# A change to a kernel

A Trainium2 kernel in raw Bass. Each change is traced through the code before it is run; then its result is given, and at the end why.

## The inputs

From the reference program:

~~~python
kernel_name = 'mk_early_fusion_d1_tok_img768_r4_b605f3'
~~~

The reference program's inputs, by name, type and shape:

~~~text
x: float32 [32, 3, 96, 96]
txt: float32 [32, 128, 192]
L0_tok_ln_gamma: float32 [3840]
L0_tok_ln_beta: float32 [3840]
L0_tok_W: float32 [192, 3840]
L0_tok_b: float32 [192]
L0_attn_w_key: float32 [512, 192]
L0_attn_w_value: float32 [512, 192]
L0_attn_w_query: float32 [512, 192]
L0_attn_w_gate: float32 [8, 192]
L0_attn_w_out: float32 [192, 512]
L0_ffn_norm_w: float32 [192]
L0_ffn_router_w: float32 [8, 192]
L0_ffn_gate_w: float32 [8, 384, 192]
L0_ffn_up_w: float32 [8, 384, 192]
L0_ffn_down_w: float32 [8, 192, 384]
~~~

## The kernel

This version passes the check below. Parts that the changes do not touch are left out, as marked.

~~~python
import itertools
from contextlib import ExitStack
import concourse.bass as bass
from concourse import mybir
ALU = mybir.AluOpType
ACT = mybir.ActivationFunctionType
AX = mybir.AxisListType
F32 = mybir.dt.float32
F32R = mybir.dt.float32r
BF16 = mybir.dt.bfloat16
I32 = mybir.dt.int32
U32 = mybir.dt.uint32
P = 128
B = 32
D = 192
# ... lines 16 to 18 left out
CH = 3
PARTS = 5
PFEAT = 16 * 16 * PARTS * CH
# ... lines 22 to 25 left out
CHUNK = 16
HEAD_S = 3 * CHUNK
CT_TILES = CHUNK // TQ
CHUNKS = -(-SEQ // CHUNK)
NH = 8
DK = 64
SPAD = CHUNKS * CHUNK
NE = 8
DE = 384
FC = DE // P
# ... lines 36 to 39 left out
D2 = D - P
LN_EPS = 1e-5
RMS_EPS = 1e-6
DECAY = 0.95
# ... lines 44 to 62 stand in the diff
TOKENS = B * SEQ
GROUP = 4
LOADS = (0, 1, 2, 4, 8, 12, 16, 20, 24, 28, 32, 36, 40, 41)
XC = D + NE
# ... lines 67 to 76 left out
class Steps:
    def __init__(self, eng, sem):
        self.eng, self.sem, self.base, self.n = eng, sem, 0, 0
    def mark(self, ins):
        self.n += 1
        return ins.then_inc(self.sem, 1)
    def wait(self):
        self.eng.wait_ge(self.sem, self.base + self.n)
    def wait_apart(self):
        self.wait()
        self.eng.nop(nofuse=True)
    def link(self, ins):
        self.mark(ins)
        self.wait()
def build(nc, pixels, bands, text, W, bias, attn_w, par, norm_w, router_w, gu_w, down_w, consts, out):
    with ExitStack() as ctx:
        ctx.enter_context(nc.allow_non_contiguous_dma("small transposed parameters"))
        base0 = nc.sbuf_base + (-nc.sbuf_base) % 64
        top = [base0]
        def at(name, shape, dt, offset):
            return nc.alloc_sbuf_tensor_at(name, shape, dt, offset=offset)
# ... lines 98 to 102 left out
        def sb(name, shape, dt=F32):
# ... lines 104 to 106 left out
            return at(name, shape, dt, room(n))
        def sem(name):
            return ctx.enter_context(nc.semaphore(name))
        r_w = room(NE * 3 * 2 * DE * 4 + NE * FC * 2 * D * 4)
        r_hres = room(TILES * D * 4)
        r_kv = room(2 * 2 * CHUNKS * P * 4)
        r_gh = room(2 * 2 * NH * D * 4)
        imgT = at("imgT", [P, 8, 4, CH, P], F32, r_w)
        band = [at(f"band{i}", [P, CH, 16, 64], F32, r_w + 49152 + 12288 * i) for i in range(2)]
        wraw = at("wraw", [P, WCOLS, D], F32, r_gh)
        aw = at("aw", [P, 3584], F32, r_gh)
# ... lines 118 to 121 left out
        x0 = at("x0", [P, D], F32, r_gh + 14336)
        x0n = at("x0n", [P, D], F32, r_gh + 15104)
        x0T = at("x0T", [DH, 2, SPAD], F32, r_gh + 15872)
        sqjunk = at("sqjunk", [P, CH, 16, 32], BF16, r_gh + 17280 + 1536)
        k0T, v0T = (at(n, [P, 4, SPAD], F32, r_gh + 17280 + 2816 * i) for i, n in enumerate(("k0T", "v0T")))
        r_wd = r_w + NE * 3 * 2 * DE * 4
        wa = at("wa", [P, NE * 3 * 2 * DE], F32R, r_w)
        wa5 = wa[:].rearrange("p (e r w f) -> p e r w f", e=NE, r=3, w=2)
        wd = at("wd", [P, NE * FC * 2 * D], F32R, r_wd)
        wd4 = wd[:].rearrange("p (g h d) -> p g h d", h=2, d=D)
        ring = [at(f"ring{i}", [P, DE], F32, r_gh + 18688 + 1536 * i) for i in range(RING)]
        wcT = at("wcT", [P, 24, 193], F32, r_kv)
# ... lines 134 to 140 stand in the diff
        sm = at("sm", [P, 512], F32, r_gh + 4096)
        arow = [at(f"arow{i}", [P, D], F32, r_gh + 6144 + 768 * i) for i in range(2)]
        crow = [at(f"crow{i}", [P, XC], F32, r_gh + 7680 + 800 * i) for i in range(2)]
        xfd = [at(f"xf{p}", [P, CT_TILES, DROW], F32, r_gh + 9280 + 3136 * p) for p in range(XBUF)]
        r_ffn = r_kv
        xh = [at(f"xh{i}", [P, 2 * P], F32R, r_ffn + 1024 * i) for i in range(2)]
        xl = [at(f"xl{i}", [P, 2 * P], F32R, r_ffn + 2048 + 1024 * i) for i in range(2)]
        sg = [at(f"sg{i}", [P, DE], F32, r_ffn + 4096 + 1536 * i) for i in range(2)]
        hh = [at(f"hh{i}", [P, DE], F32, r_ffn + 7168 + 1536 * i) for i in range(2)]
        hth = [at(f"hth{i}", [P, DE], F32R, r_ffn + 10240 + 1536 * i) for i in range(2)]
        htl = [at(f"htl{i}", [P, DE], F32R, r_ffn + 13312 + 1536 * i) for i in range(2)]
        ysb = [at(f"ysb{i}", [P, D], F32, r_ffn + 16384 + 768 * i) for i in range(2)]
        ylo = [at(f"ylo{i}", [P, D], F32, r_ffn + 17920 + 768 * i) for i in range(2)]
        yall = at("yall", [P, TILES * 2 * D], F32, r_w)
# ... lines 155 to 166 left out
        cst = sb("cst", [P, C_ALL])
        ident = sb("ident", [P, P])
        ltri = sb("ltri", [P, P], BF16)
        onesb = sb("onesb", [P, P], BF16)
        scb = sb("scb", [P, 2, D])
        sumwb, constb = scb[:, 0, :], scb[:, 1, :]
        onesf = sb("onesf", [P, P])
# ... lines 174 to 180 stand in the diff
        rwsc = sb("rwsc", [DH, 2, NE])
        gpick = sb("gpick", [P, CHUNKS, CHUNK])
        gsum = sb("gsum", [P, CHUNKS])
        kgate = sb("kgate", [P, CHUNKS])
# ... lines 185 to 205 left out
        xT = [at("xT0", [DH, 2, 512], F32, r_xT0), at("xT1", [DH, 2, 512], F32, r_gh)]
        tmp = [at(f"tmp{i}", [P, D], F32, r_xT0 + 2048 + 768 * i) for i in range(2)]
        zrow = sb("zrow", [P, DROW])
# ... lines 209 to 218 left out
        bank = [ctx.enter_context(nc.psum_tensor(f"bank{i}", [P, 512], F32)) for i in range(5)]
        pair = ctx.enter_context(nc.psum_tensor("pair", [P, 1024], F32))
        bank += [pair[:, 0:512], pair[:, 512:1024]]
        bank.append(ctx.enter_context(nc.psum_tensor("bank7", [P, 512], F32)))
        pair4 = pair[:].rearrange("p (k w) -> p k w", k=2)[:, :, 0:2 * AC].rearrange("p k (j w) -> p k j w", j=2)
# ... lines 224 to 239 stand in the diff
        s_ptok = sem("patch_tokens")
        s_v0, s_sd0, s_x0n, s_x0t, s_x0T = (sem(n) for n in ("var0", "std0", "x0_norm", "x0T_mm", "x0T_out"))
        s_wqc, s_rw8, s_h1, s_zpad = sem("queries_centred"), sem("router_in"), sem("text_normed"), sem("pads_zeroed")
        s_rsel, s_pick, s_head = sem("selection_ready"), sem("selection_mm"), sem("selection_out")
# ... lines 244 to 268 left out
        y_rows = ydram[0:2 * TOKENS, :].rearrange("(p n k) d -> p n (k d)", n=TILES, k=2)
        out_q = out.rearrange("b (n q) d -> q b n d", q=TQ)
        hres3 = hres.rearrange("p (n d) -> p n d", d=D)
        block = ctx.enter_context(nc.Block())
# ... lines 273 to 279 stand in the diff
            n = (SLOTS - max(ahead) - lo) // 2
            def there(k):
                return "".join(p for p, a in zip(parts, ahead) if 0 <= k + a < SLOTS)
# ... lines 283 to 312 left out
                eng.wait_ge(s_fin, t + n)
                for q in (2 * side, 2 * side + 1):
                    eng.dma_start(out_q[q][:, t:t + n, :], hres3[32 * q:32 * q + 32, t:t + n, :]).then_inc(s_out[side], 16)
# ... lines 316 to 334 stand in the diff
                sp.dma_start(band[i][:], bands[:, 2 + i]).then_inc(s_band[2 + i], 16)
            sp.wait_ge(s_sq, 30)
            sp.wait_ge(s_pat, PTILES)
            sp.dma_start(wd4[:, :, 1, :].bitcast(F32), down_w).then_inc(s_rawd, 16)
            for e in range(NE):
                sp.dma_start(wa5[:, e, 1].bitcast(F32), gu_w[0:P, e]).then_inc(s_rawm[e], 16)
            sp.wait_ge(s_kv, 4 * NH)
            for r in range(2 * NE):
                if r >= RING:
                    sp.wait_ge(s_lo, DOWN_UNITS + 3 * ((r - RING) // 2) + (r - RING) % 2 + 2)
                for half in range(2):
                    sp.dma_start(ring[r % RING][64 * half:64 * half + 64, :], gu_w[P:D, r // 2, r % 2]).then_inc(s_rawr[r % RING], 16)
            sp.dma_start(disp[NE * REGION:NE * REGION + P, :], zrow[:]).then_inc(s_zf, 16)
            sp.wait_ge(s_cnt, 1)
            for e in range(NE):
                n = sp.value_load(cti[0:1, 1, e:e + 1], min_val=0, max_val=TILES * P)
                sp.dma_start(disp[bass.ds(n + e * REGION, P), :], zrow[:]).then_inc(s_zf, 16)
            sp.wait_ge(s_zf, 16 * (NE + 1))
            sp.wait_ge(s_tab, 1)
            for p in range(XBUF):
                for j in range(4):
                    n = len([c for c in range(p, CHUNKS, XBUF) if 4 * c + j < TILES])
                    sp.wait_ge(s_scat[p][j], 32 * n)
            def load_slot(s, b, first=False):
                if not first:
                    sp.wait_ge(s_xst, s - 1)
                    sp.wait_ge(s_dest, s - 1)
                row = sp.value_load(tab[0:1, 0, bass.ds(s, 1)], min_val=0, max_val=NE * REGION)
                sp.dma_start(xs[b][:, 0:D], disp[bass.ds(row, P), 0:D]).then_inc(s_xs[b], 16)
                sp.dma_start(xs[b][:, D:2 * P + 3], disp[bass.ds(row, P), D1:DROW]).then_inc(s_xs[b], 16)
            load_slot(0, 0, True)
            load_slot(1, 1, True)
            with sp.Fori(0, SLOTS // 2 - 1) as i:
# ... lines 368 to 371 left out
            for b in range(2):
                sp.wait_ge(s_ys[b], 16 * ((SLOTS + 1 - b) // 2))
            for g in range(0, len(LOADS) - 1, 2):
                load_results(sp, g)
            store_results(sp, 0)
            for side in range(2):
                sp.wait_ge(s_out[side], 16 * 2 * -(-TILES // GROUP))
# ... lines 379 to 385 stand in the diff
            act.dma_start(nw8[:], norm_w.partition_broadcast(NE)).then_inc(s_rw8, 16)
            square_n = itertools.count(1)
            def square(out, src, k):
# ... lines 389 to 399 left out
                square(sqjunk[:, :, 0:8, 0:16], band[(i + 1) % 2][:, :, 0:8, 16 * j + 8:16 * j + 24], 12 * j + 3 * i + 3)
            def projection(n):
                act.wait_ge(s_k0, n + 1)
# ... lines 403 to 410 stand in the diff
                nc.scalar.activation(of_group(std1, g), of_group(mvt[:, :, 1], g), ACT.Sqrt,
                                     bias=cst[:, C_EPS:C_EPS + 1]).then_inc(s_sd1, 1)
            def add_norm(g):
                act.wait_ge(s_r1, g + 1)
                for t in LN_GROUPS[g]:
                    nc.scalar.activation(hres3[:, t, :], hres3[:, t, :], ACT.Identity, scale=a1[:, t:t + 1],
                                         bias=b1[:, t:t + 1]).then_inc(s_h1, 1)
            for p in range(9):
# ... lines 419 to 426 left out
                if p == 4:
                    act.wait_ge(s_v0, 1)
                    nc.scalar.activation(sx[:, 0:1], mv0[:, 1:2], ACT.Sqrt, bias=cst[:, C_EPS:C_EPS + 1]).then_inc(s_sd0, 1)
# ... lines 430 to 433 left out
            def keys(h):
                act.wait_ge(s_kv, h + 1)
                nc.scalar.copy(keysT[:, :, 3:CHUNKS, CHUNK * seat(h):CHUNK * seat(h) + CHUNK],
                               bank[4 + h % 4][0:DH, 0:2 * (SPAD - HEAD_S)].rearrange("p (m c s) -> p m c s", m=2, s=CHUNK)
# ... lines 438 to 441 left out
            nc.scalar.preload_act_table_set("sigmoid_and_others")
# ... lines 443 to 450 left out
            nc.scalar.preload_act_table_set("sqrt_and_others")
# ... lines 452 to 464 left out
            def rows(c):
# ... lines 466 to 468 left out
                nc.scalar.activation(crow[c % 2][:], bank[7][:, D:D + XC], ACT.Copy,
                                     scale=kgate[:, c:c + 1]).then_inc(s_rows, 1)
# ... lines 471 to 475 left out
            def std2(c):
                act.wait_ge(s_v2, c + 1)
                v = mv2[:, 0:nt(c), 1]
                nc.scalar.activation(sq[:, 0, 0:nt(c)], v, ACT.Sqrt, bias=cst[:, C_EPS:C_EPS + 1])
                nc.scalar.activation(sq[:, 1, 0:nt(c)], v, ACT.Sqrt, scale=1.0 + RMS_EPS,
                                     bias=cst[:, C_EPS + 1:C_EPS + 2]).then_inc(s_sd2, 1)
            def norm2(c):
# ... lines 483 to 487 left out
                nc.scalar.copy(xfd[x][:, 0:n, D + 1:DROW],
                               cst[:, C_DEST + 4 * c:C_DEST + 4 * c + n].unsqueeze(2).to_broadcast([P, n, 2]))
                nc.scalar.copy(xfd[x][:, 0:n, D], idxf[:, 8 * c:8 * c + 2 * n].rearrange("p (j k) -> p j k", k=2)[:, :, 0])
                for j in range(n):
                    nc.scalar.activation(xfd[c % XBUF][:, j, 0:D], hres3[:, 4 * c + j, :], ACT.Identity,
                                         scale=rs[:, c, 1, j:j + 1], bias=bb[:, c, 1, j:j + 1]).then_inc(s_xf, 1)
            def add_norm2(c):
                for j in range(nt(c)):
                    t = hres3[:, 4 * c + j, :]
                    nc.scalar.activation(t, t, ACT.Identity, scale=a2[:, c, j:j + 1],
                                         bias=bb[:, c, 0, j:j + 1]).then_inc(s_upd, 1)
            def high(n):
                if unit(n) is None:
                    if n == 0:
                        act.wait_ge(s_rawd, 16)
                    g = slice(6 * n, 6 * n + 6)
                    ins = nc.scalar.copy(wd4[:, g, 0, :], wd4[:, g, 1, :].bitcast(F32))
                else:
                    e, k = unit(n)
                    if k == 0:
                        act.wait_ge(s_rawm[e], 16)
                        ins = nc.scalar.activation(wa5[:, e, 0], wa5[:, e, 1].bitcast(F32), ACT.Copy, scale=nwab[:, 0:1])
                    else:
                        r = 2 * e + k - 1
                        act.wait_ge(s_rawr[r % RING], 32 * (r // RING + 1))
                        ins = nc.scalar.activation(wa5[:, e, 2, k - 1], ring[r % RING][:], ACT.Copy, scale=nwab[:, 1:2])
                ins.then_inc(s_hi, 1)
            act.wait_ge(s_kgr, 1)
            rows(0)
            rows(1)
            for c in range(CHUNKS):
# ... lines 519 to 530 left out
                if c + 2 < CHUNKS:
                    rows(c + 2)
# ... lines 533 to 541 left out
            nc.scalar.preload_act_table_set("silu_and_others")
            def step(k, b, parts="xsht"):
# ... lines 544 to 546 left out
                if "s" in parts:
                    act.wait_ge(s_gu, k + 2)
                    nc.scalar.activation(sg[1 - b][:], bank[2 * (1 - b)][:, 0:DE], ACT.Silu).then_inc(s_sg, 1)
                if "h" in parts:
                    act.wait_ge(s_ht, k + 1)
                    nc.scalar.copy(hth[b][:], bank[4][:, 0:DE]).then_inc(s_hth, 1)
# ... lines 553 to 565 left out
        def _(pool):
            pool.memset(onesf[:], 1.0).then_inc(s_pool, 1)
            pool.memset(ident[:], 0.0).then_inc(s_pool, 1)
# ... lines 569 to 571 left out
            pool.affine_select(out=ident[:], in_=ident[:], compare_op=ALU.not_equal, fill=1.0, base=0,
                               pattern=[[-1, P]], channel_multiplier=1)
            pool.affine_select(out=ltri[:], in_=ltri[:], compare_op=ALU.is_gt, fill=0.0, base=0,
                               pattern=[[1, P]], channel_multiplier=-1).then_inc(s_cons, 1)
# ... lines 576 to 593 left out
            with pool.Fori(0, SLOTS // 2) as i:
                for b in range(2):
                    store(2 * i + b, b)
            if SLOTS % 2:
# ... lines 598 to 628 stand in the diff
            for m in range(2):
                ins = pe.transpose(bank[7][0:DH, NE * m:NE * m + NE], rw8[:, DH * m:DH * m + DH], ident[0:NE, 0:NE])
            ins.then_inc(s_spread, 1)
            def project(dst, w, hp, a, b):
                for m in range(2):
                    ins = pe.matmul(dst, w[:, m, P * hp:P * hp + P], x0T[:, m, a:b], start=(m == 0), stop=(m == 1))
# ... lines 635 to 650 left out
            def head_kv(which, hp):
                for m in range(2):
                    for o in range(2):
                        ins = pe.matmul(bank[4 + 2 * which + o][0:DH, 192 * m:192 * m + 192].rearrange(
                                            "p (c f) -> p c f", c=3)[:, :, CHUNK * hp:CHUNK * hp + CHUNK],
# ... lines 656 to 659 left out
            def turn(c, half):
                tiles = range(4 * c + 2 * half, 4 * c + min(nt(c), 2 * half + 2))
                pe.wait_ge(s_h1, 1 + max(NORMED.index(t) for t in tiles))
                if c or half:
                    pe.wait_ge(s_xT, 2 * c + half)
                for jj, t in enumerate(tiles):
                    for m in range(2):
# ... lines 667 to 673 stand in the diff
                ins = pe.transpose(bank[2][0:DH, P * m:P * m + P], x0n[:, DH * m:DH * m + DH], ident[:])
            ins.then_inc(s_x0t, 1)
            patch(7)
            pe.wait_ge(s_attw, 16)
# ... lines 678 to 683 left out
            patch(8)
# ... lines 685 to 690 left out
            def pick(tiles):
                a, n = tiles[0], len(tiles)
                pe.matmul(x0sel[:, :, a:a + n, :], onesf[:, 0:DH], selr[:, 1, a:a + n].unsqueeze(1).to_broadcast([P, 2, n, TQ]),
# ... lines 694 to 724 left out
            def rows(c):
                if c:
                    pe.wait_ge(s_rows, 2 * c)
                for k in range(4):
                    pe.transpose(bank[7][:, DH * k:DH * k + DH], (keysT, valsT)[k // 2][:, k % 2, c, :], ident[0:DH, 0:DH])
# ... lines 730 to 762 left out
            rows(0)
            scores(0)
            rows(1)
            pe.wait_ge(s_st0, 1)
            for c in range(CHUNKS):
# ... lines 768 to 795 left out
                if c + 2 < CHUNKS:
                    rows(c + 2)
# ... lines 798 to 811 left out
            def step(k, b, parts="xght"):
                if "x" in parts:
# ... lines 814 to 816 left out
                    for m in range(2):
                        ins = pe.transpose(bank[5][:, P * m:P * m + P], xs[b][:, P * m:P * m + P], ident[:])
                    ins.then_inc(s_xst, 1)
                if "g" in parts:
# ... lines 821 to 823 left out
                    for which in range(2):
                        high, low, rest = (wa[:, bass.ds(e * (6 * DE) + 2 * DE * r + DE * which, DE)] for r in range(3))
                        acc = bank[2 * o + which][:, 0:DE]
# ... lines 827 to 832 left out
                if "h" in parts:
# ... lines 834 to 836 left out
                    for c in range(FC):
                        ins = pe.transpose(bank[4][:, P * c:P * c + P], hh[b][:, P * c:P * c + P], ident[:])
# ... lines 839 to 853 left out
                    if not isinstance(k, int) or k + 3 < TAB:
                        pe.reg_load(gate_reg[1 - b], tab[0:1, 1, bass.ds(k + 3, 1)])
            pipeline(pe, step, "xght", (2, 1, 0, -1))
# ... lines 857 to 887 stand in the diff
            st.link(v.tensor_scalar(rwm[:], rwm[:], 1.0 / D, None, ALU.mult))
            v.tensor_scalar(rw8[:], rw8[:], rwm[:], None, ALU.subtract).then_inc(s_router, 1)
            st.mark(v.memset(eb[:], 0.0))
            st.link(v.memset(smask[:], 1.0))
            st.mark(v.memset(smask[:, :, 0:1], 0.0))
            st.mark(v.memset(top8[:], 0.0))
            st.mark(v.memset(rs[:], 1.0))
            st.mark(v.memset(mv0[:], 1.0))
            st.mark(v.memset(mvt[:, 3:5, :], 1.0))
            for i in range(2):
                st.mark(v.memset(nst[i][:], 0.0))
            st.mark(v.memset(ecs[:], 0.0))
            v.memset(x0T[:], 0.0).then_inc(s_zpad, 1)
            st.wait()
            v.wait_ge(s_spread, 2)
            st.mark(v.tensor_copy(scb[:].rearrange("p k d -> p (k d)"), bank[4][:, 0:2 * D]))
            router = bank[7][0:DH, 0:2 * NE].rearrange("p (m e) -> p m e", m=2)
# ... lines 905 to 910 stand in the diff
                i, j = p // 3, p % 3
                acc = bank[PATCH_BANK[p % 4]]
                v.wait_ge(s_sq, 4 * min(p + 1, 3) + 3 * max(0, p - 2))
                st.link(v.tensor_reduce(var, sc[:, j, 3 * i + 1:3 * i + 5], AX.X, ALU.add))
                st.link(v.tensor_scalar(var, var, 1.0 / PFEAT, LN_EPS, ALU.mult, ALU.add))
                v.wait_ge(s_pat, p + 1)
                st.link(v.tensor_scalar(mean, acc[:, D:D + 1], -1.0 / PFEAT, None, ALU.mult))
                st.link(v.tensor_tensor(q, mean, mean, ALU.mult))
                v.tensor_tensor(sd2[:, 16 + p:17 + p], var, q, ALU.subtract).then_inc(s_pv, 1)
                t = tmp[p % 2]
                v.scalar_tensor_tensor(out=t[:], in0=sumwb, scalar=mean, in1=acc[:, 0:D],
                                       op0=ALU.mult, op1=ALU.add).then_inc(s_patout, 1)
            def patch_norm(p):
# ... lines 924 to 928 left out
                for q4 in range(4):
                    tt = GRID * (3 * (q4 // 2) + i) + 3 * (q4 % 2) + j
                    a, o = 32 * q4, 32 * (tt % TQ)
                    ins = v.scalar_tensor_tensor(out=hres3[o:o + 32, tt // TQ, :], in0=t[a:a + 32, :],
                                                 scalar=inv[a:a + 32, :], in1=constb[a:a + 32, :],
                                                 op0=ALU.mult, op1=ALU.add)
                ins.then_inc(s_ptok, 1)
            def bn1(tiles, at):
                for t in tiles:
                    st.mark(v.bn_stats(stats[:, t - at, :], hres3[:, t, :]))
                st.wait_apart()
                for t in tiles:
                    ins = v.bn_aggr(mvt[:, t, :], stats[:, t - at, :])
# ... lines 942 to 946 left out
            def scale1(g):
                v.wait_ge(s_sd1, g + 1)
                std, inv, den, a, b, decayed, tok = (of_group(x, g) for x in (
                    std1, rstd1, den1, a1, b1, aD, cst[:, C_TOK:C_TOK + TILES]))
                st.wait()
                st.link(v.reciprocal(inv, std))
                ins = v.scalar_tensor_tensor(out=b, in0=of_group(mvt[:, :, 0], g), scalar=-1.0, in1=inv, op0=ALU.mult, op1=ALU.mult)
                if g < 4:
                    st.mark(ins)
                else:
                    st.link(ins)
                    shape = [P, 7, TQ] if g == 4 else [P, 2, 2, TQ]
                    sel = cst[:, C_SEL:C_SEL + TQ].unsqueeze(1)
                    if g == 5:
                        sel = sel.unsqueeze(1)
                    st.mark(v.tensor_tensor(of_group(selr[:, 0], g), sel.to_broadcast(shape),
                                            inv.unsqueeze(g - 2).to_broadcast(shape), ALU.mult))
                    v.tensor_tensor(of_group(selr[:, 1], g), sel.to_broadcast(shape),
                                    b.unsqueeze(g - 2).to_broadcast(shape), ALU.mult).then_inc(s_rsel, 1)
                v.tensor_scalar(a, inv, 1.0, None, ALU.add).then_inc(s_r1, 1)
                st.link(v.tensor_scalar(den, std, 1.0, None, ALU.add))
                st.link(v.reciprocal(den, den))
                st.mark(v.tensor_tensor(decayed, den, tok, ALU.mult))
            for p in range(9):
                if p > 5:
                    patch_norm(p - 1)
                if p == 8:
                    v.wait_ge(s_ptok, 8)
                    st.mark(v.bn_stats(stats[:, 7, :], hres3[:, 7, :]))
# ... lines 976 to 982 left out
                if p == 4:
                    v.wait_ge(s_x0, 16 * 4)
                    st.mark(v.bn_stats(stats2[:, 0, :], x0[:]))
# ... lines 986 to 988 left out
                    st.link(v.tensor_reduce(wqm[:], wq, AX.X, ALU.add))
                    st.link(v.tensor_scalar(wqm[:], wqm[:], 1.0 / D, None, ALU.mult))
                    v.tensor_tensor(wq, wq, wqm[:].unsqueeze(2).to_broadcast([P, 4, D]), ALU.subtract).then_inc(s_wqc, 1)
                if p == 5:
# ... lines 993 to 995 left out
                    v.tensor_scalar(x0n[:], x0[:], mv0[:, 0:1], sx[:, 2:3], ALU.subtract, ALU.mult).then_inc(s_x0n, 1)
# ... lines 997 to 1007 left out
            for t in (3, 4, 8):
                st.mark(v.bn_stats(stats[:, t, :], hres3[:, t, :]))
# ... lines 1010 to 1014 left out
            def vals(h):
                v.wait_ge(s_kv, NH + h + 1)
                v.tensor_copy(valsT[:, :, 3:CHUNKS, CHUNK * seat(h):CHUNK * seat(h) + CHUNK],
                              bank[4 + h % 4][0:DH, 0:2 * (SPAD - HEAD_S)].rearrange("p (m c s) -> p m c s", m=2, s=CHUNK)
# ... lines 1019 to 1028 left out
            st.link(v.tensor_tensor(gpick[:], bank[3][:, 0:SPAD].rearrange("p (c s) -> p c s", s=CHUNK),
                                    cst[:, C_PICK:C_PICK + CHUNK].unsqueeze(1).to_broadcast([P, CHUNKS, CHUNK]), ALU.mult))
            v.tensor_reduce(gsum[:], gpick[:], AX.X, ALU.add).then_inc(s_gs, 1)
# ... lines 1032 to 1034 left out
            v.tensor_tensor(kgate[:], kgate[:], cst[:, C_KEY:C_KEY + CHUNKS], ALU.mult).then_inc(s_kgr, 1)
# ... lines 1036 to 1041 left out
            st.wait()
            def mask(c):
                w = P * nt(c)
                v.wait_ge(s_sc, c + 1)
                v.tensor_tensor(sm[:, 0:w].rearrange("p (t b) -> p t b", b=B),
                                bank[0][:, 0:w].rearrange("p (t b) -> p t b", b=B),
                                cst[:, C_MASK:C_MASK + TQ * nt(c)].unsqueeze(2).to_broadcast([P, TQ * nt(c), B]),
                                ALU.mult).then_inc(s_sm, 1)
            def residual(c):
                for j in range(nt(c)):
# ... lines 1052 to 1054 left out
                    v.scalar_tensor_tensor(out=hres3[:, n, :], in0=pair4[:, j // 2, j % 2, 0:D], scalar=aD[:, n:n + 1],
                                           in1=hres3[:, n, :], op0=ALU.mult, op1=ALU.add).then_inc(s_h2, 1)
            def sums(c):
                a, b = -(-nt(c) // 2), min(2, nt(c))
                zz = z[:, 0:nt(c), :].rearrange("p (k j) e -> p k j e", k=a)
                st.link(v.tensor_tensor(zz, pair4[:, 0:a, 0:b, D:XC],
                                        aD[:, 4 * c:4 * c + nt(c)].rearrange("p (k j) -> p k j", k=a).unsqueeze(3)
                                        .to_broadcast([P, a, b, NE]), ALU.mult))
                v.tensor_tensor(zz, pair4[:, 0:a, 0:b, XC:AC], zz, ALU.add).then_inc(s_z, 1)
            def stats_2(c):
                v.wait_ge(s_h2, 4 * c + nt(c))
                for j in range(nt(c)):
                    st.mark(v.bn_stats(stats2[:, j, :], hres3[:, 4 * c + j, :]))
# ... lines 1068 to 1071 left out
            def picks(c):
                n = nt(c)
                v.wait_ge(s_z, c + 1)
                if c:
                    st.mark(v.tensor_copy(eb[:, :, 0], ecs[:, :, 4]))
                v.nop(nofuse=True)
                t8 = top8[:, 32 * c:32 * c + 8 * n].rearrange("p (j e) -> p j e", e=8)
                for j in range(n):
                    st.mark(v.max(t8[:, j, :], z[:, j, :]))
                st.wait_apart()
                for j in range(n):
                    st.mark(v.max_index(i8[:, j, :], t8[:, j, :], z[:, j, :]))
                st.wait()
# ... lines 1085 to 1087 left out
                st.link(v.tensor_tensor(ohv.rearrange("p (a e) -> p a e", e=NE),
                                        cst[:, C_EXP:C_EXP + NE].unsqueeze(1).to_broadcast([P, 2 * n, NE]),
                                        fi.unsqueeze(2).to_broadcast([P, 2 * n, NE]), ALU.is_equal))
                o4 = ohv.rearrange("p (j k e) -> p j k e", k=2, e=NE)
                st.link(v.tensor_tensor(eb[:, :, 1:1 + n].rearrange("p e j -> p j e"), o4[:, :, 0, :], o4[:, :, 1, :], ALU.add))
                v.tensor_tensor_scan(ecs[:].rearrange("p e j -> p (e j)"), smask[:].rearrange("p e j -> p (e j)"),
                                     eb[:].rearrange("p e j -> p (e j)"), 0.0, ALU.mult, ALU.add).then_inc(s_e, 1)
                v.wait_ge(s_e, c + 1)
            def places(c):
# ... lines 1097 to 1100 left out
                st.link(v.tensor_tensor(ohm[:, 0:16 * n].rearrange("p (j k e) -> p j k e", k=2, e=NE),
                                        oh[:, 0:16 * n].rearrange("p (j k e) -> p j k e", k=2, e=NE),
                                        bank[6][:, RK:RK + NE * n].rearrange("p (e j) -> p j e", e=NE).unsqueeze(2)
                                        .to_broadcast([P, n, 2, NE]), ALU.mult))
                st.link(v.tensor_reduce(rk, ohm[:, 0:16 * n].rearrange("p (a e) -> p a e", e=NE), AX.X, ALU.add))
# ... lines 1106 to 1108 left out
                v.scalar_tensor_tensor(out=posu[x][:, 0:2 * n], in0=fi, scalar=float(REGION), in1=rk,
                                       op0=ALU.mult, op1=ALU.add).then_inc(s_pos, 1)
            def scale2(c):
# ... lines 1112 to 1114 left out
                st.mark(v.tensor_scalar(a2[:, c, 0:n], rs[:, c, 0, 0:n], 1.0, None, ALU.add))
                v.scalar_tensor_tensor(out=bb[:, c, :, 0:n], in0=mv2[:, 0:n, 0].unsqueeze(1).to_broadcast([P, 2, n]),
                                       scalar=-1.0, in1=rs[:, c, :, 0:n], op0=ALU.mult, op1=ALU.mult).then_inc(s_s2, 1)
                v.wait_ge(s_s2, c + 1)
            def low(n):
# ... lines 1120 to 1123 left out
                else:
                    e, k = unit(n)
                    if k == 0:
                        raw = wa5[:, e, 1]
                        ins = v.scalar_tensor_tensor(out=raw, in0=raw.bitcast(F32), scalar=nwab[:, 0:1],
                                                     in1=wa5[:, e, 0].bitcast(F32), op0=ALU.mult, op1=ALU.subtract)
                    else:
                        both = wa5[64:P, e, 2, k - 1, :]
                        ins = v.scalar_tensor_tensor(out=both, in0=ring[(2 * e + k - 1) % RING][64:P, :], scalar=nwab[64:P, 1:2],
                                                     in1=both.bitcast(F32), op0=ALU.mult, op1=ALU.subtract)
# ... lines 1134 to 1150 left out
            st.mark(v.memset(one, 1.0))
            st.mark(v.tensor_scalar(cnt, bank[6][:, RK + 64:RK + 64 + NE], float(P - 1), None, ALU.add))
            v.tensor_copy(cti[:, 1, :], bank[6][:, RK + 64:RK + 64 + NE]).then_inc(s_cnt, 1)
            st.wait()
# ... lines 1155 to 1157 left out
            st.link(v.tensor_tensor_scan(cum, one, til, 0.0, ALU.mult, ALU.add))
            st.link(v.tensor_tensor(fst, cum, til, ALU.subtract))
            sl = cst[:, C_SLOT:C_SLOT + TAB]
            past = tabf[:]
            st.link(v.tensor_tensor(past, sl.unsqueeze(2).to_broadcast([P, TAB, NE]),
                                    cum.unsqueeze(1).to_broadcast([P, TAB, NE]), ALU.is_ge))
            st.link(v.tensor_reduce(slotf[:, 0, :], past, AX.X, ALU.add))
            st.link(v.tensor_tensor(past, past, til.unsqueeze(1).to_broadcast([P, TAB, NE]), ALU.mult))
            st.link(v.tensor_reduce(slotf[:, 1, :], past, AX.X, ALU.add))
            st.link(v.tensor_tensor(slotf[:, 1, :], sl, slotf[:, 1, :], ALU.subtract))
            st.link(v.tensor_scalar(slotf[:, 2, :], slotf[:, 0, :], float(REGION // P), None, ALU.mult))
            st.link(v.tensor_tensor(slotf[:, 1, :], slotf[:, 1, :], slotf[:, 2, :], ALU.add))
            st.link(v.tensor_scalar(slotf[:, 1, :], slotf[:, 1, :], float(P), float(NE * REGION), ALU.mult, ALU.min))
            st.link(v.tensor_scalar(slotf[:, 0, :], slotf[:, 0, :], float(NE - 1), None, ALU.min))
            st.mark(v.tensor_copy(tab[:, 0, :], slotf[:, 1, :]))
            v.tensor_copy(tab[:, 1, :], slotf[:, 0, :]).then_inc(s_tab, 1)
            st.wait()
            t4 = top8[:].rearrange("p (c j e) -> p c j e", j=4, e=8)
            t3 = top8[:, 0:8 * TILES].rearrange("p (n e) -> p n e", e=8)
            st.link(v.tensor_tensor(t4, t4, rs[:, :, 1, :].unsqueeze(3).to_broadcast([P, CHUNKS, 4, 8]), ALU.mult))
            st.link(v.tensor_copy(esum[:], t3[:, :, 0]))
            v.tensor_tensor(t3, t3, esum[:].unsqueeze(2).to_broadcast([P, TILES, 8]), ALU.subtract).then_inc(s_w, 1)
            v.wait_ge(s_exp, 1)
            st.link(v.tensor_reduce(esum[:], t3, AX.X, ALU.add))
            st.link(v.reciprocal(esum[:], esum[:]))
            st.link(v.tensor_tensor(wts[:].rearrange("p (n k) -> p n k", k=2), t3[:, :, 0:2],
                                    esum[:].unsqueeze(2).to_broadcast([P, TILES, 2]), ALU.mult))
            def step(k, b, parts="xght"):
                if "x" in parts:
                    v.wait_ge(s_xst, k + 3)
                    v.scalar_tensor_tensor(out=dest[:, bass.ds(k + 2, 1)], in0=xs[b][:, 2 * P:2 * P + 1],
                                           scalar=slotf[:, 0, bass.ds(k + 2, 1)],
                                           in1=xs[b][:, 2 * P + 1 + b:2 * P + 2 + b],
                                           op0=ALU.not_equal, op1=ALU.add).then_inc(s_dest, 1)
                    v.wait_ge(s_xh, k + 3)
                    v.tensor_tensor(xl[b][:], bank[5][:, 0:2 * P], xh[b][:].bitcast(F32), ALU.subtract).then_inc(s_xlo, 1)
                if "g" in parts:
                    o = 1 - b
                    v.wait_ge(s_sg, k + 2)
                    v.tensor_tensor(hh[o][:], sg[o][:], bank[2 * o + 1][:, 0:DE], ALU.mult).then_inc(s_hh, 1)
                if "h" in parts:
                    v.wait_ge(s_hth, k + 1)
                    v.tensor_tensor(htl[b][:], bank[4][:, 0:DE], hth[b][:].bitcast(F32), ALU.subtract).then_inc(s_htl, 1)
                if "t" in parts:
# ... lines 1202 to 1205 left out
                    v.tensor_tensor(ysb[o][:], bank[6 + o][:, 0:D], ylo[o][:], ALU.add).then_inc(s_y, 1)
            pipeline(v, step, "xght", (2, 1, 0, -1), peel=2)
            v.wait_ge(s_upd, TILES)
            for n in range(TILES):
                if n % 2 == 0:
                    pair = range(n, min(n + 2, TILES))
                    for a in pair:
                        if a in LOADS:
                            v.wait_ge(s_yg[LOADS.index(a)], 16)
                    for k in range(2):
                        for a in pair:
                            t, y = hres[:, D * a:D * (a + 1)], yall[:, 2 * D * a + D * k:2 * D * a + D * k + D]
                            ins = v.scalar_tensor_tensor(out=t, in0=y, scalar=wts[:, 2 * a + k:2 * a + k + 1], in1=t,
                                                         op0=ALU.mult, op1=ALU.add)
                            if k:
                                ins.then_inc(s_fin, 1)
                            else:
                                st.mark(ins)
                        st.wait()
_INS = ['x', 'txt', 'L0_tok_ln_gamma', 'L0_tok_ln_beta', 'L0_tok_W', 'L0_tok_b', 'L0_attn_w_key', 'L0_attn_w_value',
        'L0_attn_w_query', 'L0_attn_w_gate', 'L0_attn_w_out', 'L0_ffn_norm_w', 'L0_ffn_router_w', 'L0_ffn_gate_w',
        'L0_ffn_up_w', 'L0_ffn_down_w']
def shape_constants():
    import numpy as np
    c = np.zeros((P, C_ALL), np.float64)
    p = np.arange(P)
    step = p % CHUNK
    for k in range(CHUNKS):
        c[:, C_KEY + k] = WRITE * DECAY ** (-1.0 - (CHUNK * k + step))
# ... lines 1235 to 1245 stand in the diff
    c[:, C_PAD] = 2 * (TOKENS + p)
# ... lines 1247 to 1253 stand in the diff
def lay_out(inputs):
    import numpy as np
    x, txt = inputs["x"], inputs["txt"]
    quads = np.zeros((TQ, B, CH, 64, 64), np.float32)
# ... lines 1258 to 1261 left out
    quads = quads.reshape(P, CH, 64, 64)
    def pieces(f):
        g = f.reshape(-1, 16, 16, PARTS * CH)
        cols = []
        for dr in range(-1, 3):
            y = 8 * ((dr + 1) % 2)
            for s in range(2):
                part = (1 if s == 0 else 3) if dr <= 0 else (4 if s == 0 else 2)
                for c in range(CH):
                    cols.append(g[:, y:y + 8, :, CH * part + c])
            if dr in (0, 1):
                for c in range(CH):
                    cols.append(np.roll(g[:, 8 * dr:8 * dr + 8, :, c], 8, axis=2))
        return np.ascontiguousarray(np.stack(cols).transpose(3, 2, 0, 1).reshape(P, WCOLS, -1))
    heads = np.zeros((P, 3584), np.float32)
    for k, name in enumerate(("L0_attn_w_key", "L0_attn_w_value")):
        heads[:DH, 1024 * k:1024 * k + 1024] = inputs[name].T.reshape(2, DH, 512).transpose(1, 0, 2).reshape(DH, 1024)
    for k, w in enumerate((inputs["L0_attn_w_query"], inputs["L0_attn_w_out"].T)):
        heads[:, 2048 + 768 * k:2816 + 768 * k] = w.reshape(4, P, D).transpose(1, 0, 2).reshape(P, 768)
# ... lines 1281 to 1290 stand in the diff
        "text": txt.reshape(B, TILES - PTILES, TQ, D).transpose(2, 0, 1, 3).reshape(P, TILES - PTILES, D),
        "patch_w": pieces(inputs["L0_tok_W"]),
        "patch_b": inputs["L0_tok_b"][None],
        "attn_w": heads,
        "params": small,
        "norm_w": inputs["L0_ffn_norm_w"],
        "router_w": inputs["L0_ffn_router_w"],
        "gate_up_w": np.stack([inputs["L0_ffn_gate_w"], inputs["L0_ffn_up_w"]]).transpose(3, 1, 0, 2),
        "down_w": inputs["L0_ffn_down_w"].reshape(NE, D, FC, P).transpose(3, 0, 2, 1).reshape(P, NE * FC, D),
        "consts": shape_constants(),
    }
def kernel(**inputs):
    import numpy as np
# ... lines 1304 to 1307 left out
    laid = lay_out({name: np.asarray(inputs[name]) for name in _INS})
    for name in laid:
        a = np.ascontiguousarray(laid[name])
# ... lines 1311 to 1316 left out
~~~

## The check

Each version is built for the chip and then run in the instruction-level simulator with its race detector on. The run must end, and the outputs must be finite and agree with the reference within bounds. A version can fail by a data race, a semaphore race, a deadlock, NaN or inf, wrong values, a read of memory that it has not written, or a refusal by the build. The simulator fills memory that was never written with NaN and refuses most reads of bytes that still belong to an earlier tile.

## Change 1, to the kernel above

~~~diff
--- before.py
+++ after.py
@@ -44,19 +44,19 @@
 WRITE = 0.1
 C_KEY, C_TOK = 0, CHUNKS
 C_MASK = C_TOK + TILES
-C_STAT = C_MASK + CHUNK
-C_EXP = C_STAT + 24
+C_EXP = C_MASK + CHUNK
 C_SLOT = C_EXP + NE
 C_DEST = C_SLOT + TAB
 C_PAD = C_DEST + TILES
 C_EPS = C_PAD + 2
 C_SEL = C_EPS + 2
 C_PICK = C_SEL + TQ
-C_ONE = C_PICK + CHUNK
-C_ALL = C_ONE + 2
+C_ALL = C_PICK + CHUNK
 WCOLS = 30
+WPIECE = (0, 6, 15, 24, 30)
 Q_GATE, Q_NORM, Q_GB = 0, 2 * P, 2 * P + 2
-Q_ALL = Q_GB + 2 * WCOLS
+Q_STAT = Q_GB + 2 * WCOLS
+Q_ALL = Q_STAT + 24
 EARLY = (0, 1, 2, 5, 6)
 LATE = (3, 4, 7, 8)
 DROW = D + 3
@@ -134,7 +134,8 @@
         rw8 = at("rw8", [NE, D], F32, r_kv + 18560)
         nw8 = at("nw8", [NE, D], F32, r_kv + 19328)
         biasr = at("biasr", [1, D], F32, r_kv + 20096)
-        rowsb = at("rowsb", [2, 2, D], F32, r_kv + 20864)
+        red = at("red", [P, 2, D], F32, r_kv + 20864)
+        prod = at("prod", [P, WCOLS, D], F32, r_w + NE * 3 * 2 * DE * 4)
         keysT = at("keysT", [DH, 2, CHUNKS, P], F32, r_kv)
         valsT = at("valsT", [DH, 2, CHUNKS, P], F32, r_kv + 2 * CHUNKS * P * 4)
         hres = at("hres", [P, TILES * D], F32, r_hres)
@@ -174,7 +175,7 @@
         qpar = sb("qpar", [P, Q_ALL])
         wgR = qpar[0:DH, Q_GATE:Q_NORM].rearrange("p (m f) -> p m f", m=2)
         nwab = qpar[:, Q_NORM:Q_GB]
-        gb = qpar[:, Q_GB:Q_ALL].rearrange("p (c k) -> p c k", k=2)
+        gb = qpar[:, Q_GB:Q_STAT].rearrange("p (c k) -> p c k", k=2)
         selr = sb("selr", [P, 2, PTILES + 3, TQ])
         wqm = sb("wqm", [P, 4])
         rwm = sb("rwm", [NE, 1])
@@ -224,16 +225,17 @@
         RK = 2 * AC
         s_attw, s_cst, s_par, s_bias, s_txt, s_x0 = (sem(n) for n in (
             "attn_weights_in", "consts_in", "params_in", "bias_in", "text_in", "batch0_in"))
-        s_wraw = [sem(f"patch_weights_in{i}") for i in range(2)]
-        s_img = [sem(f"pixels_in{i}") for i in range(4)]
+        s_wraw = [sem(f"patch_weights_in{i}") for i in range(4)]
+        s_img = [sem(f"pixels_in{i}") for i in range(6)]
         s_band = [sem(f"band_in{i}") for i in range(4)]
         s_rawd, s_rawm = sem("raw_down_in"), [sem(f"raw_main_in{e}") for e in range(NE)]
         s_rawr = [sem(f"raw_rest_in{i}") for i in range(RING)]
         s_pool = sem("pool_steps")
         s_dve, s_act = sem("dve_steps"), sem("act_steps")
         s_cons = sem("pool_constants")
-        s_wprep, s_row, s_rowm, s_spread, s_rowout = (sem(n) for n in (
-            "patch_weights_ready", "row_mm", "rows_masked", "row_spread", "row_out"))
+        s_wprep, s_prod, s_red, s_spread = (sem(n) for n in (
+            "patch_weights_ready", "beta_products", "rows_reduced", "row_spread"))
+        s_zrow = sem("zeros_ready")
         s_router = sem("router_centred")
         s_sq = sem("squares")
         s_pat, s_patout, s_pv, s_psd = sem("patch_mm"), sem("patch_read"), sem("patch_var"), sem("patch_std")
@@ -273,7 +275,7 @@
         def seat(h):
             return NH // 2 * (h % 2) + h // 2
         def wcol(dr):
-            return 6 * (dr + 1) + (0, 0, 3, 6)[dr + 1]
+            return WPIECE[dr + 1]
         def pipeline(eng, step, parts, ahead, peel=0):
             first, last = -max(ahead), SLOTS - 1 - min(ahead)
             lo = -min(ahead) + (-min(ahead)) % 2 + peel
@@ -316,19 +318,29 @@
         head_bank = (bank[0][:, 0:4 * HEAD_S], bank[2][:, P:P + 4 * HEAD_S])
         @block.sync
         def _(sp):
-            for i in range(2):
-                sp.dma_start(wraw[:, 15 * i:15 * i + 15, :], W[:, 15 * i:15 * i + 15, :]).then_inc(s_wraw[i], 16)
-            for i in range(2):
-                sp.dma_start(imgT[:, 2 * i:2 * i + 2], pixels[:, 2 * i:2 * i + 2]).then_inc(s_img[i], 16)
+            def weights_in(i):
+                a, b = WPIECE[i], WPIECE[i + 1]
+                sp.dma_start(wraw[:, a:b, :], W[:, a:b, :]).then_inc(s_wraw[i], 16)
+            def pixels_in(i, rows, cols):
+                sp.dma_start(imgT[:, rows, cols], pixels[:, rows, cols]).then_inc(s_img[i], 16)
+            sp.dma_start(qpar[:], par).then_inc(s_par, 16)
+            weights_in(0)
+            weights_in(1)
+            pixels_in(0, slice(0, 2), slice(0, 2))
+            weights_in(2)
+            pixels_in(1, slice(2, 4), slice(0, 2))
+            weights_in(3)
+            pixels_in(2, slice(0, 4), 2)
             for i in range(2):
                 sp.dma_start(band[i][:], bands[:, i]).then_inc(s_band[i], 16)
-            sp.dma_start(imgT[:, 4:6], pixels[:, 4:6]).then_inc(s_img[2], 16)
+            pixels_in(3, slice(0, 4), 3)
+            pixels_in(4, slice(4, 6), slice(0, 4))
             sp.dma_start(hres3[:, PTILES:TILES, :], text).then_inc(s_txt, 16)
-            sp.wait_ge(s_wprep, 1)
-            sp.wait_ge(s_row, 1)
+            sp.wait_ge(s_wprep, 4)
+            sp.wait_ge(s_prod, WCOLS)
             for q in range(TQ):
                 sp.dma_start(x0[32 * q:32 * q + 32, :], text[32 * q]).then_inc(s_x0, 16)
-            sp.dma_start(imgT[:, 6:8], pixels[:, 6:8]).then_inc(s_img[3], 16)
+            pixels_in(5, slice(6, 8), slice(0, 4))
             sp.dma_start(aw[:], attn_w).then_inc(s_attw, 16)
             for i in range(2):
                 sp.wait_ge(s_sq, 12 + 9 * i)
@@ -379,7 +391,6 @@
         @block.scalar
         def _(act):
             steps = Steps(act, s_act)
-            act.dma_start(qpar[:], par).then_inc(s_par, 16)
             act.dma_start(cst[:], consts).then_inc(s_cst, 16)
             act.dma_start(biasr[:], bias).then_inc(s_bias, 16)
             act.dma_start(rw8[:], router_w).then_inc(s_rw8, 16)
@@ -403,8 +414,14 @@
                 to = (k0T, v0T)[n // 2]
                 nc.scalar.copy(to[:, 2 * (n % 2):2 * (n % 2) + 2, HEAD_S:SPAD],
                                bank[PROJ_BANK[n]][:, 0:2 * (SPAD - HEAD_S)].rearrange("p (k s) -> p k s", k=2)).then_inc(s_k0out, 1)
-            act.wait_ge(s_wprep, 1)
-            act.wait_ge(s_row, 1)
+            nc.scalar.preload_act_table_set("sqrt_and_others")
+            act.wait_ge(s_par, 16)
+            for k in range(WCOLS):
+                if k in WPIECE:
+                    act.wait_ge(s_wraw[WPIECE.index(k)], 16)
+                nc.scalar.activation(prod[:, k, :], wraw[:, k, :], ACT.Copy, scale=gb[:, k, 1:2]).then_inc(s_prod, 1)
+            act.wait_ge(s_prod, WCOLS)
+            act.wait_ge(s_wprep, 4)
             squares(0)
             def std_text(g):
                 act.wait_ge(s_v1, g + 1)
@@ -598,31 +615,25 @@
                 store(SLOTS - 1, 0)
         @block.tensor
         def _(pe):
-            pe.wait_ge(s_par, 16)
-            for k in range(WCOLS):
-                if k % 15 == 0:
-                    pe.wait_ge(s_wraw[k // 15], 16)
-                pe.matmul(bank[4][0:2, 0:D], gb[:, k, :], wraw[:, k, :], start=(k == 0), stop=False)
-            pe.wait_ge(s_cst, 16)
-            pe.wait_ge(s_bias, 16)
-            pe.matmul(bank[4][0:2, 0:D], cst[0:1, C_ONE:C_ONE + 2], biasr[:], start=False, stop=True).then_inc(s_row, 1)
             def patch(p):
                 i, j = p // 3, p % 3
-                if p == 0:
-                    pe.wait_ge(s_wprep, 1)
-                    pe.wait_ge(s_img[0], 16)
-                if j == 0:
-                    pe.wait_ge(s_img[i + 1], 16)
+                if p:
+                    pe.wait_ge(s_img[1 + j if i == 0 else 3 + i], 16)
                 if p >= 4:
                     pe.wait_ge(s_patout, p - 3)
                 for k in range(24):
                     dr, s, c = k // 6, k // 3 % 2, k % 3
+                    if p == 0 and k % 6 == 0:
+                        pe.wait_ge(s_wprep, dr + 1)
+                        if k % 12 == 0:
+                            pe.wait_ge(s_img[k // 12], 16)
                     ins = pe.matmul(bank[PATCH_BANK[p % 4]][:, 0:193], imgT[:, 2 * i + dr, j + s, c, :], wcT[:, k, :],
                                     start=(k == 0), stop=(k == 23))
                 ins.then_inc(s_pat, 1)
             patch(0)
-            pe.wait_ge(s_rowm, 1)
-            pe.matmul(bank[4][:, 0:2 * D], onesf[0:2, :], rowsb[:].rearrange("p k d -> p (k d)"), start=True, stop=True
+            patch(1)
+            pe.wait_ge(s_red, 2)
+            pe.matmul(bank[4][:, 0:2 * D], onesf[:], red[:].rearrange("p k d -> p (k d)"), start=True, stop=True
                       ).then_inc(s_spread, 1)
             pe.wait_ge(s_cons, 1)
             pe.wait_ge(s_router, 1)
@@ -667,7 +678,7 @@
                         ins = pe.transpose(bank[1][0:DH, 256 * m + P * jj:256 * m + P * jj + P],
                                            hres3[:, t, DH * m:DH * m + DH], ident[:])
                 ins.then_inc(s_t, 1)
-            for p in range(1, 7):
+            for p in range(2, 7):
                 patch(p)
             pe.wait_ge(s_x0n, 1)
             for m in range(2):
@@ -857,31 +868,33 @@
         @block.vector
         def _(v):
             st = Steps(v, s_dve)
-            v.wait_ge(s_cst, 16)
-            st.mark(v.tensor_copy(wcT[:, :, D:D + 1], cst[:, C_STAT:C_STAT + 24].unsqueeze(2)))
             v.wait_ge(s_par, 16)
+            st.mark(v.tensor_copy(wcT[:, :, D:D + 1], qpar[:, Q_STAT:Q_ALL].unsqueeze(2)))
             for dr in range(-1, 3):
-                if dr in (-1, 1):
-                    v.wait_ge(s_wraw[(dr + 1) // 2], 16)
+                v.wait_ge(s_wraw[dr + 1], 16)
                 k, w = 6 * (dr + 1), wcol(dr)
-                st.mark(v.tensor_tensor(wcT[:, k:k + 6, 0:D], wraw[:, w:w + 6, :],
-                                        gb[:, w:w + 6, 0].unsqueeze(2).to_broadcast([P, 6, D]), ALU.mult))
+                ins = v.tensor_tensor(wcT[:, k:k + 6, 0:D], wraw[:, w:w + 6, :],
+                                      gb[:, w:w + 6, 0].unsqueeze(2).to_broadcast([P, 6, D]), ALU.mult)
                 if dr in (0, 1):
-                    st.wait()
+                    st.link(ins)
                     for s in range(2):
                         a = 64 * (1 - s)
                         for c in range(CH):
                             dst = wcT[a:a + 64, k + 3 * s + c, 0:D]
-                            st.mark(v.scalar_tensor_tensor(out=dst, in0=wraw[a:a + 64, w + 6 + c, :],
-                                                           scalar=gb[a:a + 64, w + 6 + c, 0:1], in1=dst,
-                                                           op0=ALU.mult, op1=ALU.add))
-            st.wait()
-            v.memset(zrow[:], 0.0).then_inc(s_wprep, 1)
-            v.wait_ge(s_wprep, 1)
-            v.wait_ge(s_cons, 1)
-            v.wait_ge(s_row, 1)
-            v.tensor_tensor(rowsb[:], bank[4][0:2, 0:D].unsqueeze(1).to_broadcast([2, 2, D]),
-                            ident[0:2, 0:2].unsqueeze(2).to_broadcast([2, 2, D]), ALU.mult).then_inc(s_rowm, 1)
+                            ins = v.scalar_tensor_tensor(out=dst, in0=wraw[a:a + 64, w + 6 + c, :],
+                                                         scalar=gb[a:a + 64, w + 6 + c, 0:1], in1=dst,
+                                                         op0=ALU.mult, op1=ALU.add)
+                            if s == 0 or c < CH - 1:
+                                st.mark(ins)
+                    st.wait()
+                ins.then_inc(s_wprep, 1)
+            v.wait_ge(s_wprep, 4)
+            v.tensor_reduce(red[:, 0, :], wcT[:, :, 0:D].rearrange("p k d -> p d k"), AX.X, ALU.add).then_inc(s_red, 1)
+            v.wait_ge(s_prod, WCOLS)
+            st.link(v.tensor_reduce(red[:, 1, :], prod[:].rearrange("p k d -> p d k"), AX.X, ALU.add))
+            v.wait_ge(s_bias, 16)
+            v.tensor_tensor(red[0:1, 1, :], red[0:1, 1, :], biasr[:], ALU.add).then_inc(s_red, 1)
+            v.memset(zrow[:], 0.0).then_inc(s_zrow, 1)
             v.wait_ge(s_rw8, 32)
             st.link(v.tensor_tensor(rw8[:], rw8[:], nw8[:], ALU.mult))
             st.link(v.tensor_reduce(rwm[:], rw8[:], AX.X, ALU.add))
@@ -905,6 +918,8 @@
             for i in range(2):
                 st.mark(v.tensor_copy(nst[i][:, :, XC:AC], router))
             v.tensor_copy(rwsc[:], router).then_inc(s_ns, 1)
+            v.wait_ge(s_zrow, 1)
+            v.wait_ge(s_cst, 16)
             st.link(v.tensor_copy(zrow[:, D + 1:DROW], cst[:, C_PAD:C_PAD + 2]))
             mean, var, q = (sd2[:, 25 + k:26 + k] for k in range(3))
             def patch_out(p):
@@ -1235,11 +1250,6 @@
     for n in range(TILES):
         c[:, C_TOK + n] = DECAY ** (TQ * n + p // B)
     c[:, C_MASK:C_MASK + CHUNK] = step[:, None] < np.arange(CHUNK)[None]
-    right = p >= 64
-    for k in range(24):
-        dr, s = k // 6 - 1, k // 3 % 2
-        inner = (right if s == 0 else ~right) if dr in (0, 1) else np.zeros(P, bool)
-        c[:, C_STAT + k] = 1.0 + inner
     c[:, C_EXP:C_EXP + NE] = np.arange(NE)
     c[:, C_SLOT:C_SLOT + TAB] = np.arange(TAB)
     c[:, C_DEST:C_DEST + TILES] = 2 * (np.arange(TILES)[None] + TILES * p[:, None])
@@ -1247,7 +1257,6 @@
     c[:, C_PAD + 1] = 2 * (TOKENS + P + p)
     c[:, C_SEL:C_SEL + TQ] = p[:, None] == B * np.arange(TQ)[None]
     c[:, C_PICK:C_PICK + CHUNK] = step[:, None] == np.arange(CHUNK)[None]
-    c[0, C_ONE + 1] = 1.0
     c[:, C_EPS] = LN_EPS
     c[:, C_EPS + 1] = RMS_EPS * LN_EPS
     return c.astype(np.float32)
@@ -1281,10 +1290,14 @@
     small = np.zeros((P, Q_ALL), np.float32)
     small[:DH, Q_GATE:Q_NORM] = np.repeat(inputs["L0_attn_w_gate"].reshape(4, 2, D).transpose(1, 0, 2).reshape(NH, D).T.reshape(2, DH, NH), CHUNK, axis=2
                                           ).transpose(1, 0, 2).reshape(DH, 2 * P)
+    right = np.arange(P) >= 64
+    for k in range(24):
+        dr, s = k // 6 - 1, k // 3 % 2
+        small[:, Q_STAT + k] = 1.0 + (dr in (0, 1)) * (right if s == 0 else ~right)
     small[:, Q_NORM] = inputs["L0_ffn_norm_w"][:P]
     small[:, Q_NORM + 1] = np.tile(inputs["L0_ffn_norm_w"][P:], 2)
-    small[:, Q_GB::2] = pieces(inputs["L0_tok_ln_gamma"][None])[:, :, 0]
-    small[:, Q_GB + 1::2] = pieces(inputs["L0_tok_ln_beta"][None])[:, :, 0]
+    small[:, Q_GB:Q_STAT:2] = pieces(inputs["L0_tok_ln_gamma"][None])[:, :, 0]
+    small[:, Q_GB + 1:Q_STAT:2] = pieces(inputs["L0_tok_ln_beta"][None])[:, :, 0]
     return {
         "pixels": quads.reshape(P, CH, 8, 8, 4, 16).transpose(5, 3, 2, 4, 1, 0).reshape(P, 8, 4, CH, P),
         "bands": quads.reshape(P, CH, 4, 16, 64).transpose(0, 2, 1, 3, 4),
~~~

### Trace

1. Hunks in order.
- Constants: C_STAT and C_ONE leave `cst`. Q_STAT joins `qpar`, and `WPIECE = (0, 6, 15, 24, 30)` is new.
- Buffers: `rowsb` [2,2,D] becomes `red` [P,2,D] at r_kv+20864. `prod` [P,30,192] is new at r_w+73728. `gb` ends at Q_STAT.
- Semaphores: 4 `s_wraw`, 6 `s_img`. `s_prod`, `s_red` and `s_zrow` are new; `s_row`, `s_rowm` and `s_rowout` go.
- `wcol` returns WPIECE.
- SP: weights and pixels are loaded in finer pieces, `qpar` moves to SP, and the x0 gate is `s_wprep` 4 and `s_prod` 30.
- ACT: the qpar DMA goes; 30 scaled copies into `prod` are added.
- PE: the row matmuls and the `s_rowm` wait go. patch(0) is gated per piece, patch(1) comes earlier, and the spread matmul contracts all 128 partitions of `onesf` and `red`.
- DVE: `s_wprep` counts per piece. Reductions into `red` replace the masking, and the waits on `s_cons`, `s_row` and the early `s_cst` go.
- Host: the STAT fill moves to `small`.

2. Space. LOADS ends at 41, the tile count, so SEQ = 164, CHUNKS = 11 and r_kv holds 4*11*128*4 = 22528 bytes. `wcT` ends at 18528, `biasr` occupies 20096..20864 and `red` 20864..22400. It fits. `imgT` takes r_w+0..49152 and the bands reach 73728. `prod` takes 73728..96768, inside `wd`. Disjoint from both neighbours.

3. Does the raw load of `wd4[:, :, 1, :]` overwrite `prod` while it is read? SP first does `sp.wait_ge(s_pat, PTILES)`. The ninth patch follows `pe.wait_ge(s_red, 2)` on PE, and the second `s_red` follows `st.link(v.tensor_reduce(red[:, 1, :], prod...` on DVE. That chain orders it.

4. `wcol` for dr = -1, 0, 1, 2. The old values were 0, 6+0=6, 12+3=15 and 18+6=24; WPIECE gives 0, 6, 15, 24. Same columns. Piece widths 6, 9, 9, 6 match the w+6+c extras at dr 0 and 1.

5. Pixels. patch(0) reads rows 0..3, columns 0..1: k=0 waits `s_img[0]` (rows 0..1) and k=12 waits `s_img[1]` (rows 2..3). patch(1) needs columns 1 and 2, and `s_img[1 + j]` = `s_img[2]` brings column 2. patch(2) takes `s_img[3]`. Patch 4 waits `s_img[4]` for rows 4..5, and patch 8 waits `s_img[5]` for rows 6..7. All covered.

6. `s_wprep`. dr=-1: the tensor_tensor increments. dr=0: `st.link(ins)` waits for the product and the earlier marks, then six half-partition adds run, five marked and the sixth carrying `s_wprep`. dr=1 is alike, and dr=2 increments on its product. The total is 4. Does PE at `s_wprep` 1 see column D, whose tensor_copy is only marked? The copy precedes the dr=-1 product on DVE, and the Trainium skill's tensor-engine page calls VectorE's queue strict FIFO; the copy's mark is not itself waited for by PE. The passing `patch_norm` publishes four writes with one increment on its last instruction, so the same convention is already in use here.

7. Arithmetic. Summing `wcT` over k and all partitions takes each extra column from partitions 64..127 for s=0 and 0..63 for s=1. Which three columns serve which half follows the same `w + 6 + c` for both s, so each extra column enters once in total, as in the old row matmul. Beta takes all 30 columns through `prod`. Bias is added on partition 0 only, then a sum over partitions. `scb` receives the same quantities.

8. `wraw` reuse by x0 at r_gh+14336. Readers are now DVE (`s_wprep` 4) and ACT (`s_prod` 30), and SP waits for both. Closed. ACT's 30 increments come from waits on `s_wraw` at k = 0, 6, 15, 24, the right pieces.

9. Removed waits. PE lost `s_par`, `s_wraw`, `s_cst`, `s_bias` and `s_rowm`. DVE lost `v.wait_ge(s_cons, 1)` before the masking, and the first `s_cst` wait moved later.
- `qpar`: PE follows DVE's `s_par` through `s_wprep`.
- `biasr`: DVE waits `s_bias` just before the add.
- `cst`: DVE waits `s_cst` before `zrow[:, D + 1:DROW]`, and the printed ACT Sqrt reads of `cst` follow later DVE increments. The `square` body is not printed.

10. `onesf`: who orders its write before the new matmul? The writer is Pool: `pool.memset(onesf[:], 1.0).then_inc(s_pool, 1)`. The reader is `pe.matmul(bank[4][:, 0:2 * D], onesf[:], red...`. In the old code PE waited `s_rowm`, whose DVE producer came after `v.wait_ge(s_cons, 1)`. `s_cons` is incremented by a later Pool instruction, so a path from Pool to PE existed.

11. The new path. PE's waits before the matmul are `s_wprep` 1..4, `s_img[0..2]` and `s_red` 2. `s_wprep` comes from DVE after `s_par` and `s_wraw`. `s_red` comes from DVE after `s_wprep`, `s_prod` and `s_bias`. `s_prod` comes from ACT after `s_par` and `s_wraw`. The others are DMA completions whose SP and ACT issues precede any Pool dependence: SP issues weights 0..3 and images 0..2 with no wait ahead of them. No edge leads from Pool. `pe.wait_ge(s_cons, 1)` stands in the line after the matmul, too late. Every line of that PE and DVE stretch is printed, so no omitted wait can lie there.

12. Could another engine's wait close it incidentally? The early ACT loop waits only `s_par` and `s_wraw`. The Trainium skill's overview says each engine has its own stream and engines synchronise only through semaphores. The Pool memset will usually finish microseconds earlier, so values may be right, but nothing orders the pair.

13. Remaining. The `zrow` memset now increments `s_zrow`, which DVE awaits before the copy. `red[:, 0, :]` and `red[:, 1, :]` precede `s_red` 2 on DVE. The copy-with-[P,1]-scale form is the one `crow` uses, and the rearranged reduce is a plain strided SBUF read on dim-0 partitions. No wait cycle: SP's early loads depend on nothing, and `s_red` needs neither PE nor Pool.

14. Weighing. The one fault found is the unordered write of `onesf` by Pool against its read by the spread matmul on PE. It is present on every schedule as a missing edge, so a race detector should report it; wrong values are unlikely because the memset is so early. The forecast is a data race.

Verdict before the run: it fails with a data race (chance of passing: 6 in 100).

### Result

The version failed with a data race.

~~~text
RaceCondition: Single-core race (core 0)
READ(onesf_112) without proper synchronization with prior op WRITE(onesf_112) which is Pool instruction #5, but this READ is only synchronized with Pool instructions through #4.
Prior Instruction I-1276 :  PL Memset out=[dt.float32@onesf_112_set:[[128, 128], [1, 128]]] mode=Const constant=1065353216  update:S[pool_steps]++1
Current Instruction I-1724 :  PE Matmult wait:S[rows_reduced]>=2 out=[dt.float32@bank4_set:[[512, 128], [1, 384]]] in=[dt.float32@red_69_set:[[384, 128], [1, 384]], dt.float32@onesf_112_set:[[128, 128], [1, 128]]] start_tensor_calc=True stop_tensor_calc=True tile_size=(128, 128) tile_position=(0, 0)  update:S[row_spread]++1
~~~

## Trying a fix

Steps 10 and 11 found this fault. `Pool instruction #5` is the memset of `onesf`; the matmul waiting `rows_reduced` >= 2 is covered through #4 only. The repair needs a Pool edge before it: the existing `s_cons` wait, moved ahead, covers every earlier Pool constant.

~~~diff
--- before.py
+++ after.py
@@ -633,8 +633,8 @@
             patch(0)
             patch(1)
+            pe.wait_ge(s_cons, 1)
             pe.wait_ge(s_red, 2)
             pe.matmul(bank[4][:, 0:2 * D], onesf[:], red[:].rearrange("p k d -> p (k d)"), start=True, stop=True
                       ).then_inc(s_spread, 1)
-            pe.wait_ge(s_cons, 1)
             pe.wait_ge(s_router, 1)
             for m in range(2):
~~~

`s_cons` is raised by the `ltri` select, a Pool instruction after the `onesf` memset, and the old passing order from Pool to PE rested on it. No count or space changes, and the printed Pool instructions before it need nothing from PE, so a deadlock is unlikely. What remains is a second race hidden by the first, perhaps in a left-out reader of `cst`, whose early DVE wait also went. A pass is likely. Chance of passing: 83 in 100.

The patched version passed the check.

The run confirms that with the `s_cons` wait ahead of the spread matmul the race is gone and no second fault shows; the patched version was not run on a chip. The patch cures the fault and keeps the whole change. It gives up only the chance for that matmul to run before Pool has finished `ident` and `ltri`, which it does not read. The worry about a left-out reader of `cst` was a guess, and no such race was reported.

## Why change 1 failed

The rule is that engines synchronise only through semaphores, from the Trainium skill's overview. Before the change the `onesf` read was protected by `s_rowm`, whose DVE instruction stood after `v.wait_ge(s_cons, 1)`. The moved wait serves because the `s_cons` instruction follows the memset on Pool, each Q7 core finishes its share of one instruction before the next, and completion needs all eight cores.

On a chip the same order is missing, and the matmul could multiply by unset `onesf`; how often is not known from these runs.

The trace in hindsight. Steps 10 and 11 decided it: they name the Pool memset, the PE read, the lost `s_rowm` path and the wait placed one line too late. Step 12 guesses that the memset "will usually finish microseconds earlier", and step 14 calls wrong values unlikely on that ground; no printed timing shows it. Step 6's handling of column D, step 2's space and step 13's lack of a wait cycle are consistent with the patched version's pass in the simulator. Step 9 left the `square` body open because it is not printed.

To carry over. When a change removes an intermediate step together with its waits, list which engines those waits reached through it, and check that each buffer that another engine writes and that is still read downstream has a semaphore path from its writer before the read, not one line after.
